# A change to a kernel

A Trainium2 kernel in Tile. Each change is traced through the code before it is run; then its result is given, and at the end why.

## The inputs

From the reference program:

~~~python
kernel_name = 'mk_cond_resid_d4_seqx_r4_c06ce8'
~~~

The reference program's inputs, by name, type and shape:

~~~text
x: float32 [32, 256, 256]
cond_1024: float32 [32, 256]
L0_cond_W_z: float32 [256, 256]
L0_cond_U_z: float32 [256, 256]
L0_cond_C_z: float32 [256, 256]
L0_cond_b_z: float32 [256]
L0_cond_W_r: float32 [256, 256]
L0_cond_U_r: float32 [256, 256]
L0_cond_C_r: float32 [256, 256]
L0_cond_b_r: float32 [256]
L0_cond_W: float32 [256, 256]
L0_cond_U: float32 [256, 256]
L0_cond_C: float32 [256, 256]
L0_cond_b: float32 [256]
L1_cond_W: float32 [256, 512]
L1_cond_b: float32 [256]
L1_cond_alpha: float32 [256]
L2_cond_W_f: float32 [256, 256]
L2_cond_b_f: float32 [256]
L2_cond_W_i: float32 [256, 256]
L2_cond_b_i: float32 [256]
L2_cond_W_h: float32 [256, 256]
L2_cond_b_h: float32 [256]
L3_cond_base_up: float32 [256, 256]
L3_cond_base_down: float32 [256, 256]
L3_cond_ln_gamma: float32 [256]
L3_cond_ln_beta: float32 [256]
L3_cond_W1: float32 [256, 256]
L3_cond_bias1: float32 [256]
L3_cond_W2: float32 [256, 8192]
L3_cond_bias2: float32 [8192]
~~~

## The kernel

This version passes the check below.

~~~python
from contextlib import ExitStack
import concourse.bass as bass
import concourse.tile as tile
from concourse import mybir
from concourse.masks import make_identity
from concourse._compat import with_exitstack
FP = mybir.dt.float32
BF = mybir.dt.bfloat16
AF = mybir.ActivationFunctionType
ALU = mybir.AluOpType
AX = mybir.AxisListType
PSUM = bass.MemoryType.PSUM
P = 128
B = 32
T = 256
D = 256
NC = D // P
TB = 8
Q = 4
SQ = P // Q
S = D // Q
NB = T // TB
R = 8
GB = 4
NG = B // GB
CT = 32
CB = 8
NH = T // CT
NW_H = 6
EPS = 1e-8
VECS = ["l1_alpha", "b_f", "b_i", "b_c", "gamma", "beta", "bias1"]
@with_exitstack
def kernel_body(ctx: ExitStack, tc: tile.TileContext, a, out: bass.AP):
    nc = tc.nc
    const = ctx.enter_context(tc.tile_pool(name="const", bufs=1))
    big = ctx.enter_context(tc.tile_pool(name="big", bufs=1))
    def load_w(pool, name):
        w = pool.tile([P, NC, D], FP, name=f"w_{name}", tag=f"w_{name}")
        nc.sync.dma_start(out=w, in_=a[name].rearrange("(k p) e -> p k e", p=P))
        return w
    ident = const.tile([P, P], FP, name="ident")
    make_identity(nc, ident)
    anew = const.tile([P, NC, T], FP, name="anew")
    eps_ln = const.tile([P, 1], FP, name="eps_ln")
    eps_log = const.tile([P, 1], FP, name="eps_log")
    eps_sq = const.tile([P, 1], FP, name="eps_sq")
    condT = const.tile([P, NC, B], FP, name="condT")
    vecs = const.tile([P, len(VECS), NC], FP, name="vecs")
    def flat(x):
        return x.rearrange("p c b -> p (c b)")
    def vec(name, c):
        i = VECS.index(name)
        return vecs[:, i, c : c + 1]
    X2 = big.tile([P, NC, B, T], FP, name="X2")
    hyT = const.tile([P, NC, B], FP, name="hyT")
    dram = ctx.enter_context(tc.tile_pool(name="dram", bufs=1, space=bass.MemoryType.DRAM))
    w_ada = dram.tile([B, R * 4 * D], FP, name="w_ada")
    adapted = [dram.tile([GB, P, 2, NC * D], FP, name=f"adapted_{g}") for g in range(NG)]
    waiting = [dram.tile([P, 3, NC, NW_H, CB * CT], FP, name=f"gates_{q}") for q in range(B // CB)]
    w_f, w_i, w_n = (
        big.tile([P, NC, D], FP, name=f"w_{name}", tag=f"w_{name}")
        for name in ("W_f", "W_i", "W_c")
    )
    gu = ctx.enter_context(tc.tile_pool(name="gate_units", bufs=2))
    def load_gate_weights(w, name):
        nc.sync.dma_start(out=w, in_=a[name].rearrange("(k p) e -> p k e", p=P))
    def gate_product(ps, w, e, k, rows, h0, h1):
        nc.tensor.matmul(
            ps[:, 0 : (h1 - h0) * (rows.stop - rows.start) * CT].rearrange(
                "p (h b t) -> p h b t", h=h1 - h0, t=CT
            ),
            w[:, k, e * P : (e + 1) * P],
            X2[:, k, rows, h0 * CT : h1 * CT].rearrange("p b (h t) -> p h b t", t=CT),
            start=(k == 0),
            stop=(k == NC - 1),
        )
    def gate_unit(h, q, e, banks):
        t = {}
        def multiply(name, w, k):
            gate_product(banks[name], w, e, k, slice(q * CB, (q + 1) * CB), h, h + 1)
        def unit_tile(name):
            t[name] = gu.tile([P, CB * CT], FP, name=f"gate_{name}", tag=f"gate_{name}")
            return t[name]
        def sigmoid(name):
            nc.scalar.activation(
                unit_tile(name), banks[name], AF.Sigmoid, bias=vec("b_" + name, e)
            )
        def add_up():
            nc.vector.tensor_add(unit_tile("s"), t["f"], t["i"])
        def guard():
            nc.vector.scalar_tensor_tensor(
                unit_tile("g"), t["s"], EPS, t["f"], ALU.mult, ALU.add
            )
        def store(name):
            nc.sync.dma_start(out=waiting[q][:, "gsi".index(name), e, h], in_=t[name])
        return multiply, sigmoid, add_up, guard, store
    gi = ctx.enter_context(tc.tile_pool(name="gates_in", bufs=1))
    gated = {}
    def fetch(g, i):
        name = "gsi"[i]
        pool, bufs = (gp, 2) if i == 2 and g % 3 else (gi, 1)
        tile_ = gated[name, g] = pool.tile(
            [P, NC, NH, GB * CT], FP, name=f"in_{name}", tag=f"in_{name}", bufs=bufs
        )
        q, half = divmod(g, CB // GB)
        cols = slice(half * GB * CT, (half + 1) * GB * CT)
        for e in range(NC):
            nc.sync.dma_start(out=tile_[:, e, 0:NW_H], in_=waiting[q][:, i, e, :, cols])
    with ExitStack() as rec:
        rw = rec.enter_context(tc.tile_pool(name="rec_w", bufs=1))
        xp = rec.enter_context(tc.tile_pool(name="rec_x", bufs=3))
        sp = rec.enter_context(tc.tile_pool(name="rec_s", bufs=6))
        ax = rec.enter_context(tc.tile_pool(name="aux", bufs=2))
        pa = rec.enter_context(tc.tile_pool(name="rec_pa", bufs=2, space=PSUM))
        px = rec.enter_context(tc.tile_pool(name="aux_ps", bufs=1, space=PSUM))
        U0, U1 = 2, 8
        U1_0 = 2
        CH = 256
        NW = R * 4 * D // (Q * CH)
        def four_banks(name):
            return px.tile([P, Q, 512], FP, name=name, tag="px")
        pg = px.tile([P, 2, CB * CT], FP, name="pg", tag="pg")
        def chunk_tile(name):
            return ax.tile([P, NC, Q, CH], FP, name=name, tag="w2")
        def weights(name, g):
            w = rw.tile([P, NC, Q, g * S], FP, name=f"w_{name}", tag=f"w_{name}")
            return w, a[name].rearrange("(k p) j n -> p k j n", p=P)
        def load_wq(name, g):
            w, src = weights(name, g)
            nc.sync.dma_start(out=w, in_=src)
            return w
        xTs = {}
        def load_x(i):
            xTs[i] = xp.tile([P, NC, TB, B], FP, name=f"xT_{i}", tag="xT")
            nc.sync.dma_start(out=xTs[i], in_=a["xT"][:, i])
        transfers, products, moves, additions, sigmoids, sums = ({} for _ in range(6))
        def at(when, t, f, *args):
            when.setdefault(t, []).append((f, args))
        v, v2 = (rw.tile([P, Q, CH], FP, name=name) for name in ("v", "v2"))
        part, parts = (rw.tile([P, Q, CH], BF, name=name) for name in ("part", "parts"))
        def cast(dst, src, half):
            hs = slice(2 * half, 2 * half + 2)
            nc.vector.tensor_copy(dst[:, hs], src[:, hs])
        def rest(i, half):
            hs = slice(2 * half, 2 * half + 2)
            nc.vector.scalar_tensor_tensor(
                v2[:, hs], part[:, hs], masks[i], (v2 if i else v)[:, hs], ALU.mult, ALU.add
            )
        with tc.manual_schedule():
            nc.scalar.preload_act_table_set("sqrt_and_others")
            row = rw.tile([P, Q, CH], FP, name="row")
            nc.vector.memset(row, 0.0)
            first = rw.tile([P, B], FP, name="first")
            nc.gpsimd.memset(first, 0.0)
            nc.gpsimd.memset(first[0:1], 1.0)
            nc.gpsimd.memset(eps_ln, 1e-5)
            def load_row(src):
                nc.sync.dma_start(
                    out=row[0:1].rearrange("p j n -> p (j n)"), in_=src.partition_broadcast(1)
                )
            cond = rw.tile([B, D], FP, name="cond")
            nc.sync.dma_start(out=cond, in_=a["cond"])
            nc.sync.dma_start(out=condT, in_=a["condT"].rearrange("(k p) b -> p k b", p=P))
            nc.sync.dma_start(out=vecs, in_=a["vecs"])
            load_row(a["bias_rows"])
            w_c = chunk_tile("w_c")[:, :, :, 0 : 3 * S]
            for k in range(NC):
                nc.sync.dma_start(
                    out=w_c[:, k], in_=a["C_rzh"][k * P : (k + 1) * P]
                )
            w_1 = load_w(rw, "W1")
            load_x(0)
            w_x = load_wq("W_rzh", 3)
            w_urz = load_wq("U_rz", 2)
            w_uh = load_wq("U_h", 1)
            w_1z = load_wq("l1_Wz", 1)
            w_1h = load_wq("l1_Wh", 1)
            load_x(1)
            down = load_w(rw, "base_down")
            up = load_w(rw, "base_upT")
            masks = []
            for s in range(1, 3):
                mask = rw.tile([P, 1], FP, name=f"mask_{s}")
                nc.gpsimd.memset(mask, -1.0)
                nc.gpsimd.memset(mask[0 : s * B], 0.0)
                masks.append(mask)
            eye3f = rw.tile([P, B], FP, name="eye3f")
            for s in range(1, 3):
                nc.gpsimd.tensor_add(
                    eye3f,
                    ident[:, 0:B] if s == 1 else eye3f,
                    ident[:, s * B : (s + 1) * B],
                )
            eye3 = rw.tile([P, B], BF, name="eye3")
            nc.gpsimd.tensor_copy(eye3, eye3f)
            mu = rw.tile([B, 1], FP, name="mu")
            nc.vector.tensor_reduce(mu, cond, AX.X, ALU.add)
            nc.vector.tensor_scalar(mu, mu, 1.0 / D, None, ALU.mult)
            xc = rw.tile([B, D], FP, name="xc")
            nc.vector.tensor_scalar(xc, cond, mu, None, ALU.subtract)
            sq = rw.tile([B, D], FP, name="sq")
            nc.vector.tensor_mul(sq, xc, xc)
            var = rw.tile([B, 1], FP, name="var")
            nc.vector.tensor_reduce(var, sq, AX.X, ALU.add)
            sd = rw.tile([B, 1], FP, name="sd")
            nc.scalar.activation(sd, var, AF.Sqrt, bias=eps_ln[:B], scale=1.0 / D)
            nc.scalar.preload_act_table_set("gelu_and_others")
            rs = rw.tile([B, 1], FP, name="rs")
            nc.vector.reciprocal(rs, sd)
            nc.vector.tensor_scalar(xc, xc, rs, None, ALU.mult)
            leak = rw.tile([P, NC], FP, name="leak")
            i = VECS.index("l1_alpha")
            nc.gpsimd.tensor_scalar(leak, vecs[:, i], -1.0, 1.0, ALU.mult, ALU.add)
            def rows_into(ps, j0):
                for s in range(Q):
                    nc.tensor.matmul(
                        ps[s * B : (s + 1) * B],
                        first,
                        row[:, j0 : j0 + 2].rearrange("p j n -> p (j n)"),
                        start=True,
                        stop=False,
                        skip_group_check=True,
                        tile_position=(0, s * B),
                    )
            ahead = four_banks("ahead")
            halves = [ahead[:, half] for half in range(2)]
            for half in range(2):
                rows_into(halves[half], 2 * half)
            pt, ph = (
                ahead[:, bank, 0 : NC * B].rearrange("p (c b) -> p c b", b=B) for bank in (2, 3)
            )
            for k in range(NC):
                if k == 1:
                    for e in range(NC):
                        nc.tensor.transpose(pt[:, e], xc[:, e * P : (e + 1) * P], ident[:B, :B])
                for half, pv in enumerate(halves):
                    hs = slice(2 * half, 2 * half + 2)
                    for s in range(Q):
                        nc.tensor.matmul(
                            pv[s * B : (s + 1) * B].rearrange("p (j n) -> p j n", j=2)[
                                :, :, 0 : 3 * S
                            ],
                            condT[:, k, :],
                            w_c[:, k, hs, :],
                            start=False,
                            stop=False,
                            skip_group_check=True,
                            tile_position=(0, s * B),
                        )
            cT = rw.tile([P, NC, B], FP, name="cT")
            for k in range(NC):
                nc.vector.tensor_scalar(
                    cT[:, k], pt[:, k], vec("gamma", k), vec("beta", k), ALU.mult, ALU.add
                )
            for half, pv in enumerate(halves):
                hs = slice(2 * half, 2 * half + 2)
                nc.vector.tensor_copy(v[:, hs].rearrange("p j n -> p (j n)"), pv)
            cast(part, v, 0)
            cast(part, v, 1)
            rest(0, 0)
            for e in range(NC):
                for k in range(NC):
                    nc.tensor.matmul(
                        ph[:, e],
                        w_1[:, k, e * P : (e + 1) * P],
                        cT[:, k, :],
                        start=(k == 0),
                        stop=(k == NC - 1),
                    )
            for e in range(NC):
                nc.scalar.activation(hyT[:, e, :], ph[:, e], AF.Gelu, bias=vec("bias1", e))
            nc.scalar.preload_act_table_set("sigmoid_and_others")
        for t, (f, *args) in (
            (1, (rest, 0, 1)),
            (2, (cast, part, v2, 0)),
            (3, (cast, part, v2, 1)),
            (4, (rest, 1, 0)),
            (5, (rest, 1, 1)),
            (6, (cast, parts, v2, 0)),
            (6, (cast, parts, v2, 1)),
        ):
            at(additions, t, f, *args)
        def piece(first, add, *args):
            t = max(first, piece.next)
            at(additions, t, add, *args)
            piece.next = t + 1
            return t
        piece.next = 0
        def ada_weights(n, t):
            c0 = n * Q * CH
            tiles = {}
            def load(k, half):
                if k == half == 0:
                    tiles["w2"] = chunk_tile("w2")
                hs = slice(2 * half, 2 * half + 2)
                at_col = c0 + 2 * half * CH
                nc.sync.dma_start(
                    out=tiles["w2"][:, k, hs],
                    in_=a["W2"][:, k, at_col : at_col + 2 * CH].rearrange(
                        "p (j n) -> p j n", j=2
                    ),
                )
            def load_bias():
                b2 = tiles["b2"] = ax.tile([P, CH], FP, name="b2", tag="b2")
                for j in range(Q):
                    nc.sync.dma_start(
                        out=b2[j * B : (j + 1) * B],
                        in_=a["bias2"][c0 + j * CH : c0 + (j + 1) * CH].partition_broadcast(B),
                    )
            def multiply(k):
                if k == 0:
                    tiles["pw"] = four_banks("pw")[:, 0, 0:CH]
                for j in range(Q):
                    done = nc.tensor.matmul(
                        tiles["pw"][j * B : (j + 1) * B],
                        hyT[:, k, :],
                        tiles["w2"][:, k, j, :],
                        start=(k == 0),
                        stop=(k == NC - 1),
                        skip_group_check=True,
                        tile_position=(0, j * B),
                    )
                return done
            def move():
                wn = tiles["wn"] = ax.tile([P, CH], FP, name="wn", tag="wn")
                nc.scalar.copy(wn, tiles["pw"])
            def add(half):
                wn, hs = tiles["wn"], bass.ts(half, CH // 2)
                return nc.gpsimd.tensor_add(wn[:, hs], wn[:, hs], tiles["b2"][:, hs])
            def store():
                for j in range(Q):
                    nc.sync.dma_start(
                        out=w_ada[:, c0 + j * CH : c0 + (j + 1) * CH],
                        in_=tiles["wn"][j * B : (j + 1) * B],
                    )
            for k in range(NC):
                for half in range(2):
                    at(transfers, t - 5 + 2 * k + half, load, k, half)
            at(transfers, t - 2, load_bias)
            for k in range(NC):
                at(products, t + k, multiply, k)
            at(moves, t + 2, move)
            for half in range(2):
                at(additions, t + 2 + half, add, half)
            at(transfers, t + 4, store)
        A1, B1, A2, B2 = range(4)
        CUTS = [slice(c * D // 5, (c + 1) * D // 5) for c in range(5)]
        wbs = {}
        def ada_rows(g):
            wb = wbs[g] = ax.tile([P, 4, D], FP, name="wb", tag="wb")
            for j in range(GB):
                nc.sync.dma_start(
                    out=wb[j * SQ : j * SQ + R],
                    in_=w_ada[g * GB + j].rearrange("(r s d) -> r s d", s=4, d=D),
                )
        def ada_matrix(g, m, c, t):
            left, right, base = ((A2, B2, down), (B1, A1, up))[m]
            pw = four_banks("pw")[:, :, 0:D]
            ws = {}
            def multiply():
                for j in range(GB):
                    rows = slice(j * SQ, j * SQ + R)
                    nc.tensor.matmul(
                        pw[:, j],
                        wbs[g][rows, left, c * P : (c + 1) * P],
                        wbs[g][rows, right, :],
                        start=True,
                        stop=True,
                        tile_position=(j * SQ, 0),
                    )
            def add(cut):
                if cut.start == 0:
                    ws[g] = ax.tile([P, GB, D], FP, name="wm", tag="wm")
                nc.vector.tensor_add(
                    ws[g][:, :, cut],
                    pw[:, :, cut],
                    base[:, c, cut].unsqueeze(1).to_broadcast([P, GB, cut.stop - cut.start]),
                )
            def store(j):
                nc.sync.dma_start(
                    out=adapted[g][j, :, m, c * D : (c + 1) * D], in_=ws[g][:, j]
                )
            at(products, t, multiply)
            for cut in CUTS:
                done = piece(t + 1, add, cut)
            for j in range(GB):
                at(transfers, done + 1 + j // 2, store, j)
            return done
        t = 5
        for n in range(NW):
            ada_weights(n, t)
            t += 4
        t += 4
        for g in range(NG):
            at(transfers, t - 3 if g == 0 else t - 8, ada_rows, g)
            for m in range(2):
                for c in range(NC):
                    t = 1 + ada_matrix(g, m, c, t)
        for i, (w, name) in enumerate(((w_f, "W_f"), (w_i, "W_i"), (w_n, "W_c"))):
            at(transfers, 26 + 2 * i, load_gate_weights, w, name)
        free = [t for t in range(CT + 3, T) if t not in products]
        free = sorted(free + list(range(T - 24, T - 4, 2)))
        for h in range(NW_H):
            for q in range(B // CB):
                for e in range(NC):
                    while free[0] < (h + 1) * CT + 3:
                        free.pop(0)
                    multiply, sigmoid, add_up, guard, store = gate_unit(
                        h, q, e, {"f": pg[:, 0], "i": pg[:, 1]}
                    )
                    for name, w in (("f", w_f), ("i", w_i)):
                        for k in range(NC):
                            t = free.pop(0)
                            at(products, t, multiply, name, w, k)
                        at(sigmoids, t, sigmoid, name)
                    at(sums, t + 1, add_up)
                    at(sums, t + 2, guard)
                    for n, name in enumerate("isg"):
                        at(transfers, t + 2 + n // 2 + (n == 2), store, name)
        assert max(*transfers, *products, *moves, *additions, *sums) <= T
        def due(when, t):
            return [f(*args) for f, args in when.get(t, ())]
        def product(ps, cols, hT, w):
            for k in range(NC):
                for j in range(Q):
                    last = nc.tensor.matmul(
                        ps[j * B : (j + 1) * B, cols],
                        hT[:, k, :],
                        w[:, k, j, :],
                        start=False,
                        stop=False,
                        skip_group_check=True,
                        tile_position=(0, j * B),
                    )
            return last
        def after(later, earlier):
            tc.add_manual_dep(
                later.ins,
                earlier.ins.name,
                mybir.DependencyInfo(mybir.DependencyClass.Sync, mybir.DependencyReason.DATA),
                reason="a wait taken early",
            )
        def begin(tag, cols, steps, t):
            n = cols.stop - cols.start
            left, right = (ident[:, 0:B], v) if t < 8 else (eye3, parts)
            ps = pa.tile([P, 512], FP, name=f"p_{tag}", tag=f"p_{tag}", bufs=2 if tag == "0" else 1)
            for j in range(Q):
                nc.tensor.matmul(
                    ps[j * B : (j + 1) * B, 0 : steps * n].rearrange("p (u n) -> p u n", n=n),
                    left,
                    right[:, j, cols].unsqueeze(1).to_broadcast([P, steps, n]),
                    start=True,
                    stop=False,
                    skip_group_check=True,
                    tile_position=(0, j * B),
                )
            return ps
        def cols_0(t, first, last):
            at = t // 2 % U0 * 3 * S
            return slice(at + first * S, at + (last + 1) * S)
        def cols_1(s):
            u = s if s < U1_0 else (s - U1_0) % U1
            return slice(u * S, (u + 1) * S)
        def step_tile(name):
            return sp.tile([P, NC, B], FP, name=name, tag=name)
        others = [rw.tile([P, S, 2], FP, name=f"other_{i}") for i in range(4)]
        for other in others:
            nc.gpsimd.memset(other, 0.0)
        def pair_tile(name, bufs=3):
            return sp.tile([P, S, 2], FP, name=name, tag=name, bufs=bufs)
        def multiply_add(name, other, pairs, parts=1):
            done = pair_tile(name)
            for part in range(parts):
                ns = bass.ts(part, S // parts)
                nc.vector.tensor_tensor_scan(
                    *(x[:, ns].rearrange("p n u -> p (n u)") for x in (done, other, pairs)), 0.0,
                    ALU.mult, ALU.add,
                )
            return done[:, :, 1]
        def turned(name, src):
            dst = step_tile(name)
            for c in range(NC):
                nc.vector.transpose(dst[:, c], src[:, bass.ts(c, B)])
            return dst
        def by_chunk(x):
            return x.rearrange("p (c b) -> p c b", b=B)
        def x_of(t):
            return xTs[t // TB][:, :, t % TB, :]
        p_0, p_1, pairs1, h1s = {}, {}, {}, {}
        def project(t):
            if t // 2 % U0 == 0:
                ps = begin("0", slice(0, 3 * S), U0, t)
                for u in range(U0):
                    p_0[t + 2 * u] = ps
            return product(p_0[t], cols_0(t, 0, 2), x_of(t), w_x)
        def begin_1(s, steps):
            ps = begin("1", slice(3 * S, 4 * S), steps, s)
            for u in range(steps):
                p_1[s + u] = ps
        with tc.manual_schedule():
            h1T = condT
            project(0)
            late = None
            def finish_1():
                nonlocal h1T
                s, pre = late
                h1T = h1s[s] = step_tile("h1T")
                nc.scalar.activation(flat(h1T), pre, AF.Tanh)
            def residual(s):
                return nc.gpsimd.tensor_add(
                    X2[:, :, :, s], by_chunk(pairs1.pop(s)[:, :, 0]), h1s.pop(s)
                )
            for t in range(T + 1):
                s, run0, run1 = t - 1, t < T, t >= 1
                due(transfers, t)
                if run0 and t % TB == 0 and t // TB + 2 < NB:
                    load_x(t // TB + 2)
                if run0:
                    keep = pair_tile("keep")
                    z, kept = keep[:, :, 0], keep[:, :, 1]
                    if t > 0:
                        rz_done = product(p_0[t], cols_0(t, 0, 1), hT, w_urz)
                        r = sp.tile([P, S], FP, name="r", tag="r")
                        nc.scalar.activation(r, p_0[t][:, cols_0(t, 0, 0)], AF.Sigmoid)
                    else:
                        nc.gpsimd.memset(kept, 0.0)
                    z_done = nc.scalar.activation(z, p_0[t][:, cols_0(t, 1, 1)], AF.Sigmoid)
                if late is not None:
                    finish_1()
                    late = None
                due(moves, t)
                due(products, t)
                if run1:
                    if s == 0:
                        begin_1(0, U1_0)
                    done = product(p_1[s], cols_1(s), by_chunk(pairs1[s][:, :, 0]), w_1z)
                    if run0:
                        after(done, z_done)
                rh_done = kept_done = None
                if run0 and t > 0:
                    rh = sp.tile([P, S], FP, name="rh", tag="rh")
                    for c in range(NC):
                        cs = bass.ts(c, B)
                        rh_done = nc.vector.tensor_mul(rh[:, cs], r[:, cs], h[:, cs])
                    rhT = turned("rhT", rh)
                    product(p_0[t], cols_0(t, 2, 2), rhT, w_uh)
                    kept_done = nc.vector.scalar_tensor_tensor(
                        kept, z, 1.0, h, ALU.subtract, ALU.mult, reverse0=True
                    )
                    after(kept_done, rz_done)
                if t >= 3:
                    done = residual(t - 3)
                    if rh_done is not None:
                        after(done, rh_done)
                for done in due(additions, t):
                    if done is not None:
                        after(done, kept_done)
                due(sums, t)
                if run1:
                    product(p_1[s], cols_1(s), h1T, w_1h)
                if run0:
                    other = others[t % 2]
                    nc.scalar.activation(other[:, :, 1], p_0[t][:, cols_0(t, 2, 2)], AF.Tanh)
                    h = multiply_add("h", other, keep, NC)
                    hT = turned("hT", h)
                    pairs1[t] = pair_tile("pairs1", 6)
                    nc.gpsimd.tensor_add(by_chunk(pairs1[t][:, :, 0]), x_of(t), hT)
                    if t + 1 < T:
                        project(t + 1)
                if run1:
                    gt = sp.tile([P, S], FP, name="gt", tag="gt")
                    nc.scalar.activation(gt, p_1[s][:, cols_1(s)], AF.Sigmoid)
                    for c in range(NC):
                        nc.scalar.activation(
                            by_chunk(pairs1[s][:, :, 1])[:, c], h1T[:, c], AF.Copy,
                            scale=leak[:, c : c + 1],
                        )
                    if t % U1 == U1_0 and run0:
                        begin_1(t, min(U1, T - t))
                    due(sigmoids, t)
                    other = others[2 + t % 2]
                    nc.vector.transpose(other[:, :, 1], gt)
                    late = s, multiply_add("pre", other, pairs1[s])
            for g, i in ((0, 2), (0, 0), (0, 1)):
                fetch(g, i)
            finish_1()
            for s in (T - 2, T - 1):
                residual(s)
    nc.gpsimd.memset(anew, 1.0)
    nc.gpsimd.memset(anew[:, :, 0:1], 0.0)
    nc.gpsimd.memset(eps_log, EPS)
    nc.gpsimd.memset(eps_sq, EPS * EPS)
    gp = ctx.enter_context(tc.tile_pool(name="cum_g", bufs=2))
    ap = ctx.enter_context(tc.tile_pool(name="ad", bufs=4))
    pp = ctx.enter_context(tc.tile_pool(name="cum_ps", bufs=2, space=PSUM))
    def group_tile(name, bufs=None, cols=T):
        return gp.tile([P, GB, NC, cols], FP, name=name, tag=name, bufs=bufs)
    fs, ss, ccs, ws, pcs, parts_f = {}, {}, {}, {}, {}, {}
    matrices, mids, ys = {}, {}, {}
    LATE = slice(NW_H, NH)
    def late_gates(g, e):
        ps = pp.tile([P, 2, 256], FP, name="ps_g", tag="ps_g")
        for gate, w in enumerate((w_f, w_i)):
            for k in range(NC):
                gate_product(ps[:, gate], w, e, k, slice(g * GB, (g + 1) * GB), NW_H, NH)
        dst = parts_f[g, e] = gu.tile([P, 256], FP, name="gate_f", tag="gate_f")
        nc.scalar.activation(dst, ps[:, 0], AF.Sigmoid, bias=vec("b_f", e))
        nc.scalar.activation(late(g, "i", e), ps[:, 1], AF.Sigmoid, bias=vec("b_i", e))
    def late(g, name, e):
        return gated[name, g][:, e, LATE].rearrange("p h n -> p (h n)")
    def late_sum(g, e):
        return nc.vector.tensor_add(late(g, "s", e), parts_f[g, e], late(g, "i", e))
    def late_guard(g, e):
        return nc.vector.scalar_tensor_tensor(
            late(g, "g", e), late(g, "s", e), EPS, parts_f.pop((g, e)), ALU.mult, ALU.add
        )
    def candidate(g, u):
        r, e = divmod(u, NC)
        b0 = g * GB + r * 2
        ps = pp.tile([P, 512], FP, name="ps_c", tag="ps_c")
        pcs[g, u] = ps.rearrange("p (h n) -> p h n", h=NH)
        for k in range(NC):
            gate_product(ps, w_n, e, k, slice(b0, b0 + 2), 0, NH)
    def weigh(g, u):
        r, e = divmod(u, NC)
        m = gated["i", g][:, e, :, r * 2 * CT : (r + 1) * 2 * CT]
        return nc.vector.scalar_tensor_tensor(
            m, pcs.pop((g, u)), vec("b_c", e), m, ALU.add, ALU.mult
        )
    def logs(g, q):
        if g not in fs:
            fs[g], ss[g] = group_tile("f", 1), group_tile("s", 1)
        for name, dst, eps in (("g", fs[g], eps_sq), ("s", ss[g], eps_log)):
            nc.scalar.activation(
                dst[:, 2 * q : 2 * q + 2].rearrange("p b e (h t) -> p (e h) b t", t=CT),
                gated[name, g].rearrange("p e h (b t) -> p (e h) b t", t=CT)[
                    :, :, 2 * q : 2 * q + 2
                ],
                AF.Ln,
                bias=eps,
            )
    def sum_logs(g, b, e):
        if g not in ccs:
            ccs[g], ws[g] = group_tile("cc", cols=T + 1), group_tile("w")
            nc.gpsimd.memset(ccs[g][:, :, :, 0:1], 0.0)
        return nc.vector.tensor_tensor_scan(
            ccs[g][:, b, e, 1 : T + 1], fs[g][:, b, e], ss[g][:, b, e], 0.0,
            ALU.add, ALU.subtract,
        )
    def exponents(g, b):
        return nc.vector.tensor_add(ws[g][:, b], ccs[g][:, b, :, 0:T], ss[g][:, b])
    def exps(g, b):
        for e in range(NC):
            w, cc = ws[g][:, b, e], ccs[g][:, b, e]
            nc.scalar.activation(w, w, AF.Exp, bias=cc[:, T : T + 1], scale=-1.0)
        cc = ccs[g][:, b, :, 1 : T + 1]
        nc.scalar.activation(cc, cc, AF.Exp)
    def scale_new(g, b):
        w = ws[g][:, b].rearrange("p e (h t) -> p (e h) t", t=CT)
        m = gated["i", g].rearrange("p e h n -> p (e h) n")[:, :, b * CT : (b + 1) * CT]
        return nc.vector.tensor_mul(w, m, w)
    def sum_new(g, b):
        w = flat(ws[g][:, b])
        return nc.vector.tensor_tensor_scan(w, flat(anew), w, 0.0, ALU.mult, ALU.add)
    def add_first(g, b, e):
        row, w = g * GB + b, ws[g][:, b, e]
        return nc.vector.scalar_tensor_tensor(
            w, ccs[g][:, b, e, 1 : T + 1], condT[:, e, row : row + 1], w, ALU.mult, ALU.add
        )
    def add_hidden(g, b):
        x = X2[:, :, g * GB + b, :]
        after(nc.gpsimd.tensor_add(x, x, ws[g][:, b]), on_vector)
    def load_matrices(row):
        wt = matrices[row] = ap.tile([P, 2, NC, D], FP, name="wt", tag="wt")
        nc.sync.dma_start(
            out=wt.rearrange("p m c d -> p m (c d)"), in_=adapted[row // GB][row % GB]
        )
    def times(row, m, src):
        ps = pp.tile([P, NC, T], FP, name="ps_l3", tag="ps_l3", bufs=4)
        for e in range(NC):
            for k in range(NC):
                nc.tensor.matmul(
                    ps[:, e, :],
                    matrices[row][:, m, k, e * P : (e + 1) * P],
                    src[:, k, :],
                    start=(k == 0),
                    stop=(k == NC - 1),
                )
        return ps
    def middle(g, b):
        row = g * GB + b
        ps = times(row, 0, X2[:, :, row, :])
        mids[row] = ap.tile([P, NC, T], FP, name="mid", tag="mid", bufs=5)
        nc.scalar.activation(mids[row], ps, AF.Gelu)
    def last(g, b):
        row = g * GB + b
        ys[row] = times(row, 1, mids.pop(row))
    def finish(g, b):
        row = g * GB + b
        y = ap.tile([P, NC, T], FP, name="y", tag="y")
        done = nc.vector.tensor_add(y, ys.pop(row), X2[:, :, row, :])
        nc.sync.dma_start(out=out[:, row], in_=y)
        if row + GB < B:
            load_matrices(row + GB)
        return done
    STAGES = {
        "lf": (late_gates, 0), "ls": (late_sum, 0), "lg": (late_guard, 0),
        "c": (candidate, 0), "m": (weigh, 0), "ln": (logs, 0), "in": (fetch, -1),
        "sum": (sum_logs, 1), "w": (exponents, 1), "exp": (exps, 1),
        "new": (scale_new, 2), "cum": (sum_new, 2), "h0": (add_first, 2), "x": (add_hidden, 2),
        "mid": (middle, 2), "last": (last, 2), "y": (finish, 2),
    }
    TURN = """
        lf:0 new:2 new:3 cum:2 sum:0.0 mid:1 in:2 mid:0 sum:1.0 cum:3 h0:2.0 lf:1 sum:0.1
        sum:3.1 last:1 sum:1.1 sum:3.0 w:1 exp:1 h0:3.1 h0:2.1 w:0 ls:0 h0:3.0 ls:1 c:0
        sum:2.0 w:3 lg:0 lg:1 x:2 m:0 y:1 x:3 exp:0 last:0 c:1 m:1 exp:3 c:3 y:0 mid:2 mid:3
        new:1 sum:2.1 new:0 w:2 cum:0 cum:1 c:2 h0:0.1 h0:0.0 exp:2 ln:1 h0:1.1 h0:1.0 ln:0
        last:2 x:1 m:3 last:3 y:2 in:1 x:0 m:2 in:0 y:3
    """
    with tc.manual_schedule():
        for row in range(GB):
            load_matrices(row)
        tables, on_vector = False, None
        for turn in range(NG + 2):
            for word in TURN.split():
                name, place = word.split(":")
                f, ago = STAGES[name]
                args = [int(n) for n in place.split(".")]
                if name in ("new", "cum", "h0", "x") and args[0] < 2:
                    ago -= 1
                g = turn - ago
                if not 0 <= g < NG:
                    continue
                if name in ("exp", "ln"):
                    if not tables:
                        nc.scalar.preload_act_table_set("natural_log_exp_and_others")
                    tables = True
                elif name in ("lf", "mid"):
                    tables = False
                on_vector = f(g, *args) or on_vector
def _laid_out(v):
    import numpy as np
    v = {k: np.asarray(x) for k, x in v.items()}
    packed = [
        v["L1_cond_alpha"], v["L2_cond_b_f"], v["L2_cond_b_i"], v["L2_cond_b_h"],
        v["L3_cond_ln_gamma"], v["L3_cond_ln_beta"], v["L3_cond_bias1"],
    ]
    w1 = v["L1_cond_W"].T
    w2 = v["L3_cond_W2"].reshape(NC, P, 4, D, R).transpose(1, 0, 4, 2, 3)
    def quarters(*ws):
        cut = [w.reshape(*w.shape[:-1], NC, Q, SQ) for w in ws]
        x = np.stack(cut, axis=-4)
        x = np.moveaxis(x, -2, -4)
        return x.reshape(*x.shape[:-4], Q, len(ws) * S)
    named = {
        "xT": v["x"].reshape(B, NB, TB, NC, P).transpose(4, 1, 3, 2, 0),
        "cond": v["cond_1024"],
        "condT": v["cond_1024"].T,
        "vecs": np.stack(packed).reshape(len(VECS), NC, P).transpose(2, 0, 1),
        "C_rzh": quarters(v["L0_cond_C_r"], v["L0_cond_C_z"], v["L0_cond_C"]),
        "W_rzh": quarters(v["L0_cond_W_r"], v["L0_cond_W_z"], v["L0_cond_W"]),
        "U_rz": quarters(v["L0_cond_U_r"], v["L0_cond_U_z"]),
        "U_h": quarters(v["L0_cond_U"]),
        "l1_Wz": quarters(w1[D:]), "l1_Wh": quarters(w1[:D]),
        "bias_rows": quarters(
            v["L0_cond_b_r"], v["L0_cond_b_z"], v["L0_cond_b"], v["L1_cond_b"]
        ).reshape(-1),
        "W_f": v["L2_cond_W_f"].T, "W_i": v["L2_cond_W_i"].T, "W_c": v["L2_cond_W_h"].T,
        "base_down": v["L3_cond_base_down"], "base_upT": v["L3_cond_base_up"].T,
        "W1": v["L3_cond_W1"],
        "W2": w2.reshape(P, NC, R * 4 * D),
        "bias2": v["L3_cond_bias2"].reshape(4, D, R).transpose(2, 0, 1).reshape(-1),
    }
    return {k: np.ascontiguousarray(x) for k, x in named.items()}
def kernel(**inputs):
    import numpy as np
    import concourse.bacc as bacc
    from concourse.bass_utils import run_bass_kernel_spmd
    nc = bacc.Bacc("TRN2", target_bir_lowering=False, num_devices=1)
    arrays, args = {}, {}
    for name, x in _laid_out(inputs).items():
        arrays[f"in_{name}_dram"] = x
        args[name] = nc.dram_tensor(
            f"in_{name}_dram", x.shape, mybir.dt.from_np(x.dtype), kind="ExternalInput"
        ).ap()
    out = nc.dram_tensor("out_0_dram", (P, B, NC, T), FP, kind="ExternalOutput").ap()
    with tile.TileContext(nc) as tc:
        kernel_body(tc, args, out)
    r = run_bass_kernel_spmd(nc, [arrays], core_ids=[0])
    y = np.asarray(r.results[0]["out_0_dram"]).reshape(P, B, NC, T)
    return np.ascontiguousarray(y.transpose(1, 3, 2, 0)).reshape(B, T, D)
~~~

## The check

Each version is built for the chip and then run in the instruction-level simulator with its race detector on. The run must end, and the outputs must be finite and agree with the reference within bounds. A version can fail by a data race, a semaphore race, a deadlock, NaN or inf, wrong values, a read of memory that it has not written, or a refusal by the build. The simulator fills memory that was never written with NaN and refuses most reads of bytes that still belong to an earlier tile. Tile gives a tile its slot at its first write; tiles of one tag take their slots in the order in which the code first writes them, while other ready work may be reordered; a deadlock over slots is found when the kernel is built.

## Change 1, to the kernel above

~~~diff
--- before.py
+++ after.py
@@ -96,32 +96,48 @@
         return multiply, sigmoid, add_up, guard, store
     gi = ctx.enter_context(tc.tile_pool(name="gates_in", bufs=1))
     gated = {}
-    def fetch(g, i):
+    def fetch_chunk(g, i, e):
         name = "gsi"[i]
-        pool, bufs = (gp, 2) if i == 2 and g % 3 else (gi, 1)
-        tile_ = gated[name, g] = pool.tile(
-            [P, NC, NH, GB * CT], FP, name=f"in_{name}", tag=f"in_{name}", bufs=bufs
-        )
+        if e == 0:
+            pool, bufs = (gp, 2) if i == 2 and g % 3 else (gi, 1)
+            gated[name, g] = pool.tile(
+                [P, NC, NH, GB * CT], FP, name=f"in_{name}", tag=f"in_{name}", bufs=bufs
+            )
         q, half = divmod(g, CB // GB)
         cols = slice(half * GB * CT, (half + 1) * GB * CT)
+        nc.sync.dma_start(out=gated[name, g][:, e, 0:NW_H], in_=waiting[q][:, i, e, :, cols])
+    def fetch(g, i):
         for e in range(NC):
-            nc.sync.dma_start(out=tile_[:, e, 0:NW_H], in_=waiting[q][:, i, e, :, cols])
+            fetch_chunk(g, i, e)
+    am = ctx.enter_context(tc.tile_pool(name="matrices", bufs=4))
+    matrices = {}
+    def load_matrix(row, m):
+        if m == 0:
+            matrices[row] = am.tile([P, 2 * NC * D], FP, name="wt", tag="wt").rearrange(
+                "p (m c d) -> p m c d", m=2, d=D
+            )
+        nc.sync.dma_start(
+            out=flat(matrices[row][:, m]), in_=adapted[row // GB][row % GB, :, m]
+        )
     with ExitStack() as rec:
         rw = rec.enter_context(tc.tile_pool(name="rec_w", bufs=1))
         xp = rec.enter_context(tc.tile_pool(name="rec_x", bufs=3))
         sp = rec.enter_context(tc.tile_pool(name="rec_s", bufs=6))
         ax = rec.enter_context(tc.tile_pool(name="aux", bufs=2))
         pa = rec.enter_context(tc.tile_pool(name="rec_pa", bufs=2, space=PSUM))
-        px = rec.enter_context(tc.tile_pool(name="aux_ps", bufs=1, space=PSUM))
+        ahead = ExitStack()
+        ph_pool = ahead.enter_context(tc.tile_pool(name="ahead_ps", bufs=1, space=PSUM))
         U0, U1 = 2, 8
         U1_0 = 2
         CH = 256
         NW = R * 4 * D // (Q * CH)
         def four_banks(name):
             return px.tile([P, Q, 512], FP, name=name, tag="px")
-        pg = px.tile([P, 2, CB * CT], FP, name="pg", tag="pg")
         def chunk_tile(name):
-            return ax.tile([P, NC, Q, CH], FP, name=name, tag="w2")
+            return [
+                am.tile([P, Q * CH], FP, name=name, tag="wt").rearrange("p (j n) -> p j n", j=Q)
+                for k in range(NC)
+            ]
         def weights(name, g):
             w = rw.tile([P, NC, Q, g * S], FP, name=f"w_{name}", tag=f"w_{name}")
             return w, a[name].rearrange("(k p) j n -> p k j n", p=P)
@@ -163,10 +179,10 @@
             nc.sync.dma_start(out=condT, in_=a["condT"].rearrange("(k p) b -> p k b", p=P))
             nc.sync.dma_start(out=vecs, in_=a["vecs"])
             load_row(a["bias_rows"])
-            w_c = chunk_tile("w_c")[:, :, :, 0 : 3 * S]
+            w_c = [w[:, :, 0 : 3 * S] for w in chunk_tile("w_c")]
             for k in range(NC):
                 nc.sync.dma_start(
-                    out=w_c[:, k], in_=a["C_rzh"][k * P : (k + 1) * P]
+                    out=w_c[k], in_=a["C_rzh"][k * P : (k + 1) * P]
                 )
             w_1 = load_w(rw, "W1")
             load_x(0)
@@ -222,13 +238,10 @@
                         skip_group_check=True,
                         tile_position=(0, s * B),
                     )
-            ahead = four_banks("ahead")
-            halves = [ahead[:, half] for half in range(2)]
+            halves = [ph_pool.tile([P, 512], FP, name=f"pv_{half}") for half in range(2)]
             for half in range(2):
                 rows_into(halves[half], 2 * half)
-            pt, ph = (
-                ahead[:, bank, 0 : NC * B].rearrange("p (c b) -> p c b", b=B) for bank in (2, 3)
-            )
+            pt, ph = (ph_pool.tile([P, NC, B], FP, name=name) for name in ("pt", "ph"))
             for k in range(NC):
                 if k == 1:
                     for e in range(NC):
@@ -241,7 +254,7 @@
                                 :, :, 0 : 3 * S
                             ],
                             condT[:, k, :],
-                            w_c[:, k, hs, :],
+                            w_c[k][:, hs, :],
                             start=False,
                             stop=False,
                             skip_group_check=True,
@@ -270,6 +283,9 @@
             for e in range(NC):
                 nc.scalar.activation(hyT[:, e, :], ph[:, e], AF.Gelu, bias=vec("bias1", e))
             nc.scalar.preload_act_table_set("sigmoid_and_others")
+            ahead.close()
+        px = rec.enter_context(tc.tile_pool(name="aux_ps", bufs=1, space=PSUM))
+        pg = px.tile([P, 2, CB * CT], FP, name="pg", tag="pg")
         for t, (f, *args) in (
             (1, (rest, 0, 1)),
             (2, (cast, part, v2, 0)),
@@ -295,7 +311,7 @@
                 hs = slice(2 * half, 2 * half + 2)
                 at_col = c0 + 2 * half * CH
                 nc.sync.dma_start(
-                    out=tiles["w2"][:, k, hs],
+                    out=tiles["w2"][k][:, hs],
                     in_=a["W2"][:, k, at_col : at_col + 2 * CH].rearrange(
                         "p (j n) -> p j n", j=2
                     ),
@@ -314,7 +330,7 @@
                     done = nc.tensor.matmul(
                         tiles["pw"][j * B : (j + 1) * B],
                         hyT[:, k, :],
-                        tiles["w2"][:, k, j, :],
+                        tiles["w2"][k][:, j, :],
                         start=(k == 0),
                         stop=(k == NC - 1),
                         skip_group_check=True,
@@ -400,6 +416,7 @@
             at(transfers, 26 + 2 * i, load_gate_weights, w, name)
         free = [t for t in range(CT + 3, T) if t not in products]
         free = sorted(free + list(range(T - 24, T - 4, 2)))
+        stored = {}
         for h in range(NW_H):
             for q in range(B // CB):
                 for e in range(NC):
@@ -416,7 +433,13 @@
                     at(sums, t + 1, add_up)
                     at(sums, t + 2, guard)
                     for n, name in enumerate("isg"):
-                        at(transfers, t + 2 + n // 2 + (n == 2), store, name)
+                        stored[q] = t + 2 + n // 2 + (n == 2)
+                        at(transfers, stored[q], store, name)
+        for n, (row, m) in enumerate((row, m) for row in range(GB) for m in range(2)):
+            at(transfers, T - 48 + 2 * n, load_matrix, row, m)
+        for n, (i, e) in enumerate((i, e) for i in (2, 0, 1) for e in range(NC)):
+            at(transfers, min(stored[0] + 2 + 2 * n, T), fetch_chunk, 0, i, e)
+        print("STORED", stored)
         assert max(*transfers, *products, *moves, *additions, *sums) <= T
         def due(when, t):
             return [f(*args) for f, args in when.get(t, ())]
@@ -484,6 +507,9 @@
             return dst
         def by_chunk(x):
             return x.rearrange("p (c b) -> p c b", b=B)
+        def by_halves(dst, src, function):
+            for c in range(NC):
+                nc.scalar.activation(dst[:, bass.ts(c, B)], src[:, bass.ts(c, B)], function)
         def x_of(t):
             return xTs[t // TB][:, :, t % TB, :]
         p_0, p_1, pairs1, h1s = {}, {}, {}, {}
@@ -521,7 +547,7 @@
                     if t > 0:
                         rz_done = product(p_0[t], cols_0(t, 0, 1), hT, w_urz)
                         r = sp.tile([P, S], FP, name="r", tag="r")
-                        nc.scalar.activation(r, p_0[t][:, cols_0(t, 0, 0)], AF.Sigmoid)
+                        by_halves(r, p_0[t][:, cols_0(t, 0, 0)], AF.Sigmoid)
                     else:
                         nc.gpsimd.memset(kept, 0.0)
                     z_done = nc.scalar.activation(z, p_0[t][:, cols_0(t, 1, 1)], AF.Sigmoid)
@@ -560,7 +586,7 @@
                     product(p_1[s], cols_1(s), h1T, w_1h)
                 if run0:
                     other = others[t % 2]
-                    nc.scalar.activation(other[:, :, 1], p_0[t][:, cols_0(t, 2, 2)], AF.Tanh)
+                    by_halves(other[:, :, 1], p_0[t][:, cols_0(t, 2, 2)], AF.Tanh)
                     h = multiply_add("h", other, keep, NC)
                     hT = turned("hT", h)
                     pairs1[t] = pair_tile("pairs1", 6)
@@ -581,8 +607,6 @@
                     other = others[2 + t % 2]
                     nc.vector.transpose(other[:, :, 1], gt)
                     late = s, multiply_add("pre", other, pairs1[s])
-            for g, i in ((0, 2), (0, 0), (0, 1)):
-                fetch(g, i)
             finish_1()
             for s in (T - 2, T - 1):
                 residual(s)
@@ -596,7 +620,7 @@
     def group_tile(name, bufs=None, cols=T):
         return gp.tile([P, GB, NC, cols], FP, name=name, tag=name, bufs=bufs)
     fs, ss, ccs, ws, pcs, parts_f = {}, {}, {}, {}, {}, {}
-    matrices, mids, ys = {}, {}, {}
+    mids, ys = {}, {}
     LATE = slice(NW_H, NH)
     def late_gates(g, e):
         ps = pp.tile([P, 2, 256], FP, name="ps_g", tag="ps_g")
@@ -671,10 +695,8 @@
         x = X2[:, :, g * GB + b, :]
         after(nc.gpsimd.tensor_add(x, x, ws[g][:, b]), on_vector)
     def load_matrices(row):
-        wt = matrices[row] = ap.tile([P, 2, NC, D], FP, name="wt", tag="wt")
-        nc.sync.dma_start(
-            out=wt.rearrange("p m c d -> p m (c d)"), in_=adapted[row // GB][row % GB]
-        )
+        for m in range(2):
+            load_matrix(row, m)
     def times(row, m, src):
         ps = pp.tile([P, NC, T], FP, name="ps_l3", tag="ps_l3", bufs=4)
         for e in range(NC):
@@ -718,8 +740,6 @@
         last:2 x:1 m:3 last:3 y:2 in:1 x:0 m:2 in:0 y:3
     """
     with tc.manual_schedule():
-        for row in range(GB):
-            load_matrices(row)
         tables, on_vector = False, None
         for turn in range(NG + 2):
             for word in TURN.split():
~~~

### Trace

1. Hunks in order.
 - `fetch` is split into `fetch_chunk(g, i, e)`: tags `in_g/in_s/in_i`, reads `waiting[q]`.
 - New pool `am` (bufs=4, tag `wt`) on `ctx`; `matrices` and `load_matrix(row, m)` move up.
 - `px` and `pg` are no longer made at the top of `rec`; the PSUM pool `ahead_ps` is opened instead, holding `pv_0`, `pv_1`, `pt`, `ph`.
 - `chunk_tile` returns a list of two `wt` tiles; the `w_c` DMA, the `w_c` matmul, the W2 load and the W2 matmul follow it.
 - `ahead.close()`, then `px` and `pg` are opened.
 - `stored` records times; eight `load_matrix` and six `fetch_chunk` calls enter `transfers`; one `print` is added.
 - `by_halves` splits the `r` Sigmoid and the candidate Tanh.
 - The tail fetches, the old `matrices` dict, the old `load_matrices` body and its first four calls go.

2. SBUF space. The old `w2` tag cost 2 × (2·4·256·4 = 8192) = 16384 bytes in `ax`. The new `wt` costs 4 × (1024·4 = 4096) = 16384 bytes in `am`, live throughout. After `rec`, the old `ap` tag `wt` cost 4 × (2·2·256·4) = 16384 bytes and is gone. Both phases hold the same total. `gi` was already open around `rec`, so early fetches add nothing. The space question closes.

3. PSUM space. `pa` holds `p_0` × 2 and `p_1` × 1, 3 banks. `ahead_ps` holds four padded banks: 7 in all. After closing, `px` holds `px` (4 banks) and `pg` (2·256·4 = 2048 bytes, 1 bank): 8 in all, exactly the 16 KiB. Could the four small tiles share a tag? Each has its own `name`; `others = [rw.tile(..., name=f"other_{i}") ...]` in a bufs=1 pool needs four simultaneously live tiles the same way, and all four are memset and then used alternately. So names separate the slots.

4. Accumulation in `ahead_ps`. `rows_into(halves[half], 2 * half)` writes all 512 columns of each quadrant with `start=True`; the `w_c` products follow with `start=False`. The Trainium skill's PSUM page says `first_mm` clears bits over the bank in the quadrants written. `pv_0` and `pv_1` are separate banks, and so are `pt` and `ph`, so no other group's start clears these bits. The transposes in `pt` do not accumulate. In `ph`, e=1 starts only after e=0's k=1 has finished, so the clear loses nothing. `tensor_copy(v..., pv)` reads all written columns.

5. Does closing `ahead_ps` early let `pw` or `pg` land on data still being read? The last readers are the `v` copies (VectorE), `tensor_scalar(cT...)` and the Gelu on `ph`, all issued before `ahead.close()`. `ph` is not referenced afterwards. The first `pw` write is at t=5, the first `pg` write at t=35. A tile's release depends on all its accessors, and the same mechanism carries `rec`'s PSUM to `pp`. The nesting is last in, first out: `ahead` was opened after `pa`, and `px` enters `rec` after it closes. `four_banks` looks `px` up only when called, first at step 5. `gate_unit` receives `pg` after its creation. No premature use is found; whether closing a pool inside `manual_schedule` is accepted is not shown by a printed line, and is a small residual risk.

6. Slots of `wt`. `w_c` takes two tiles. Chunk n has t = 5+4n and loads at 4n..4n+3, with products at 4n+5 and 4n+6. Chunk 0 loads at steps 0..3 into the other two slots. Chunk 1 loads at 4..7 into `w_c`'s, whose matmuls ended in the prologue. Chunk 2's k=0 tile is written at step 8, after chunk 0's product k=0 at step 5; its k=1 tile at step 10, after step 6. Chunk 7 loads at 28..31 and multiplies at 33 and 34. Every waited-on reader is issued before the waiting DMA, so no cycle forms.

7. Shapes. `w_c[k]` is [128,4,192] and `a["C_rzh"][k*P:(k+1)*P]` is [128,4,192]. The matmul operand `w_c[k][:, hs, :]` is [128,2,192], matching the output view. `tiles["w2"][k][:, hs]` is [128,2,256] against the same source; `[:, j, :]` is [128,256] against `pw`. Both k indices are loaded: the loop runs over `range(NC)` with two halves each.

8. Matrices. `load_matrix` runs at 208, 210, ..., 222, rows 0..3, m=0 before m=1, so `matrices[row]` exists for m=1. The four tiles take the four slots, free since step 34. Who writes `adapted[0]`? The matrices start at t=41, 47, 53, 59; the last cuts finish at 64 and its stores are at 65 and 66, well before 208 in program order. The DRAM tile carries the dependency. `flat(matrices[row][:, m])` is [128,512], as is `adapted[...][row % GB, :, m]`. `times` indexes `[:, m, k, e*P:(e+1)*P]` on the "p m c d" view: same layout as before.
 Later, `finish` loads row+4 after `last` of that row. If slots rotate strictly, row 5 waits on row 0's `last:0`, which is PE work that needs none of the blocked DMA. No cycle.

9. Gate fetches. Is the last `waiting[0]` store earlier than the fetch? Free steps start at 35: six up to 40, then five of every six up to step 232, with duplicates from 232. Rounds h=0..4 use 4·2·4·5 = 160 slots, ending at step 225. The `while` never skips, since 32 slots per round exceed about 27 free steps. For h=5, q=0: e=0 takes 226, 228, 229, 230; e=1 takes 231, 232, 232, 233. So t=233 and `stored[0]` = 237 (the "g" store, 233+2+1+1). Fetches go at 239, 241, 243, 245, 247, 249. All six h and both e are stored by 237. The `min(..., T)` cap is not reached, and would in any case append after the stores. The remaining 24 slots end at 249, so the last store is at 253, and the assertion holds.

10. Names in `fetch_chunk`. For g=0, `i == 2 and g % 3` is 0, so `(gi, 1)` is chosen and the undefined `gp` is not touched. e=0 precedes e=1 for every i, so `gated[name, 0]` exists. h=6,7 are filled by `late_gates` and `late_sum`/`late_guard` before `weigh` and `logs`, as those lines show (`lf`, `ls`, `lg` before `m:0` and `ln`). Later groups go through `fetch`, with both e calls.

11. Python scope. The new `for n, (row, m)` rebinds `row`, formerly the bias-row tile read by `rows_into` and `load_row`. Both are called only inside the earlier block, so nothing sees the integer. Rebinding `i`, `e`, `n`, `m` meets no closure that reads them free. `flat` is defined before `load_matrix`. The `print` emits no instruction.

12. Split activations. S=64 and `bass.ts(c, 32)` for c=0,1 cover all 64 columns. `r` halves feed `rh[:, cs]`. `other[:, :, 1]` halves feed the scan parts `bass.ts(part, 32)`; column 0 was memset. ScalarE reads PSUM fp32 and writes SBUF, which is legal. PE next touches that bank after reads that Tile serializes by bank. Could half of `other` be overwritten while the scan of t-2 reads it? Tile orders that write after the read, and the tile alternates by `t % 2`. `after(kept_done, rz_done)` and `after(done, z_done)` name instructions that still exist and precede them.

13. Weighing. No fault is found. The riskiest new access is the `pw`/`pg` write onto banks of the closed `ahead_ps`; it is closed by every reader standing before `ahead.close()` and by releases depending on all accessors. Second is the early fetch of `waiting[0]`, closed by `stored[0] + 2 + 2 * n` = 239 or later against a last store at 237. The forecast is a pass.

Verdict before the run: it passes the check (chance of passing: 88 in 100).

### Result

The version passed the check.

## Why change 1 passed

A near version produced NaN or inf:

~~~text
NonfiniteError: gates_0_85 has 16384 nan elements, 16.666666666666664%
~~~

From that version to this one:

~~~diff
--- before.py
+++ after.py
@@ -417,4 +417,5 @@
         free = [t for t in range(CT + 3, T) if t not in products]
         free = sorted(free + list(range(T - 24, T - 4, 2)))
+        stored = {}
         for h in range(NW_H):
             for q in range(B // CB):
@@ -433,9 +434,11 @@
                     at(sums, t + 2, guard)
                     for n, name in enumerate("isg"):
-                        at(transfers, t + 2 + n // 2 + (n == 2), store, name)
+                        stored[q] = t + 2 + n // 2 + (n == 2)
+                        at(transfers, stored[q], store, name)
+        for n, (row, m) in enumerate((row, m) for row in range(GB) for m in range(2)):
+            at(transfers, T - 48 + 2 * n, load_matrix, row, m)
         for n, (i, e) in enumerate((i, e) for i in (2, 0, 1) for e in range(NC)):
-            at(transfers, T - 40 + 2 * n, fetch_chunk, 0, i, e)
-        for n, (row, m) in enumerate((row, m) for row in range(GB) for m in range(2)):
-            at(transfers, T - 28 + 2 * n, load_matrix, row, m)
+            at(transfers, min(stored[0] + 2 + 2 * n, T), fetch_chunk, 0, i, e)
+        print("STORED", stored)
         assert max(*transfers, *products, *moves, *additions, *sums) <= T
         def due(when, t):
~~~

The easiest place to break is the early gate fetch. `fetch_chunk(0, i, e)` copies all six `h` blocks of `waiting[0]`, and change 1 moves it from after the step loop into `transfers`. The data dependency only helps if the stores come first in program order.

Counting the free steps, round `h=5` starts at step 226. Its `q=0` units end at 230 (e=0) and 233 (e=1), so their stores fall at 232, 234, 235 and 237. `stored[0]` is therefore 237, and `min(stored[0] + 2 + 2 * n, T)` places the six fetches at 239, 241, ..., 249. Every block of `waiting[0]` is written by then.

The near version used `T - 40 + 2 * n`, which gives 216 to 226, all before the first `h=5` store at 232. Its message fits: one fetch reads 128 · 6 · 128 = 98304 elements, and 16384 of them, one sixth, are NaN. That is one `h` block of six. `gates_0_85` is evidently the tile named `gates_0`, though the message does not say which fetch reported it.

The `load_matrix` move from 228 to 208 is not the cause. Its stores to `adapted[0]` end at step 66 either way.

The rule comes from the check (memory never written is NaN) and from the schedule arithmetic in the code.

On a chip. No chip run of this version is shown, and a pass in the simulator leaves that open.

The trace in hindsight. Step 9 decided it. Its numbers recount correctly: 226, 228, 229, 230, then 231, 232, 232, 233, `stored[0]` 237, fetches 239 to 249, last slot 249, last store 253. One statement in step 5 is false: `four_banks` is not first called at step 5. `ada_matrix` calls `four_banks("pw")` in its own body, while the schedule is being filled and before the step loop runs. This does no harm, because `px` is opened before those calls and the first write to such a tile is still at step 5. Step 5 left one doubt, whether closing `ahead_ps` inside `manual_schedule` is accepted; that rested on builder behaviour not printed, and the pass settles it for the build and the simulator. Step 8's strict slot rotation was an assumption, and the pass shows only that the build found no deadlock.

To carry over. When a DRAM read is moved into a step-indexed schedule, compute the step of the last store to every block it reads, and check that the read is issued later in program order.
